# A change to a kernel

A Trainium2 kernel in raw Bass. Each change is traced through the code before it is run; then its result is given, and at the end why.

## The inputs

From the reference program:

~~~python
kernel_name = 'mk_adaln_attn_ffn_d1_seqx_r8_79da38'
~~~

The reference program's inputs, by name, type and shape:

~~~text
x: float32 [8, 128, 512]
itok_Bx16_0_63: int32 [8, 16]
itok_B_207_1644: int32 [8]
itok_B_1_14: int32 [8]
L0_cond_Wq: float32 [4096, 512]
L0_cond_Wk: float32 [1024, 512]
L0_cond_Wv: float32 [1024, 512]
L0_cond_Wo: float32 [512, 4096]
L0_cond_q_norm_w: float32 [128]
L0_cond_k_norm_w: float32 [128]
L0_cond_k_cache: float32 [64, 32, 8, 128]
L0_cond_v_cache: float32 [64, 32, 8, 128]
L0_attn_w_gate: float32 [1376, 512]
L0_attn_w_up: float32 [1376, 512]
L0_attn_w_down: float32 [512, 1376]
L0_cond2_weight: float32 [16, 512, 512]
L0_ffn_packed_w: int32 [131072]
L0_ffn_packed_b: int32 [256]
L0_ffn_scale_w: float32 []
L0_ffn_scale_b: float32 []
~~~

## The kernel

This version passes the check below. Parts that the changes do not touch are left out, as marked.

~~~python
import math
from contextlib import ExitStack
import concourse.bass as bass
from concourse import mybir
F32 = mybir.dt.float32
F32R = mybir.dt.float32r
BF16 = mybir.dt.bfloat16
I32 = mybir.dt.int32
U32 = mybir.dt.uint32
U16 = mybir.dt.uint16
ALU = mybir.AluOpType
ACT = mybir.ActivationFunctionType
P = 128
B, S, DM = 8, 128, 512
D, HQ, HK = 128, 32, 8
# ... lines 16 to 25 left out
STEPS = HK * B
# ... lines 27 to 29 left out
FI = 1376
DROP = FI // 2
FCH = [(i * P, min(P, FI - i * P)) for i in range((FI + P - 1) // P)]
# ... lines 33 to 37 left out
W_PIECES = [(slice(0, 2), slice(0, GQ)), (slice(2, NK), slice(0, GQ)), (slice(0, NK), slice(GQ, GW))]
WO_HALVES = [slice(0, REP // 2), slice(REP // 2, REP)]
ALL_BANKS = range(len(BANKS3))
LAST_BANK = len(BANKS3) - 1
# ... lines 42 to 46 left out
STEP_SIZES = (650.0, 900.0, 1200.0)
# ... lines 48 to 50 left out
ALL_ADDED = STEPS
TAIL = STEPS - 3
WG_FREE = (STEPS - 6, STEPS - 4, STEPS - 3, STEPS - 2)
FIRST = 3
# ... lines 55 to 65 left out
def wait(eng, sem, n):
    if n > 0:
        eng.wait_ge(sem, n)
def at_most(n):
    return min(n, STEPS)
def aligned(at):
    return -(-at // 32) * 32
def product3(pe, out, left, right, start, stop):
    pe.matmul(out, left[0], right[0], start=start, stop=False)
    pe.matmul(out, left[0], right[1], start=False, stop=False)
    return pe.matmul(out, left[1], right[0], start=False, stop=stop)
def adaln_attn_ffn(nc, xt, xn, lens, pages, ids, wqkv, wo, qw, kw, kc, vc, wg, wu, wd, wa, pw, pb, scales,
                   consts, out):
    with ExitStack() as whole:
        def semaphore(name):
            return whole.enter_context(nc.semaphore(name))
# ... lines 82 to 88 stand in the diff
        pages_in = semaphore("pages_in")
# ... lines 90 to 102 left out
        wo_lo_done = [semaphore(f"wo_lo_done{n}") for n in range(2)]
# ... lines 104 to 110 stand in the diff
        mask_done = semaphore("mask_done")
# ... lines 112 to 148 left out
        acc_added = semaphore("acc_added")
# ... lines 150 to 152 left out
        with ExitStack() as phase1:
            sb = tensors(phase1)
            ps = lambda name, n: phase1.enter_context(nc.psum_tensor(name, [P, n], F32))
# ... lines 156 to 224 left out
        wd_in = semaphore("wd_in")
        wa_in = semaphore("wa_in")
        xn_in = semaphore("xn_in")
        out_done = semaphore("out_done")
        wu_hi_done = semaphore("wu_hi_done")
# ... lines 230 to 236 stand in the diff
        upped = semaphore("upped")
        silu_done = semaphore("silu_done")
# ... lines 239 to 252 stand in the diff
        x1_turned = semaphore("x1_turned")
# ... lines 254 to 265 left out
        res_done = semaphore("res_done")
# ... lines 267 to 270 left out
        with ExitStack() as phase2:
            sb = tensors(phase2)
            ps = lambda name, n: phase2.enter_context(nc.psum_tensor(name, [P, n], F32))
            gu_ps = [ps(f"gu_ps{j}", 1536) for j in (1, 0)][::-1]
            turn2_ps, out_ps = ps("turn2_ps", 512), ps("out_ps", 512)
            NF = len(FCH)
            def placed(at):
                def place(name, shape, dt=F32, size=4):
                    here = nc.alloc_sbuf_tensor_at(name, [P, *shape], dt, offset=at[0])
                    at[0] = aligned(at[0] + math.prod(shape) * size)
                    return here
                return place
            def twice(at, name, shape):
                return [nc.alloc_sbuf_tensor_at(name + kind, [P, *shape], dt, offset=at)
                        for kind, dt in (("_raw", F32), ("_lo", F32R))]
            big = NK * FI * 4
            wg_raw, wg_lo = twice(weights_at, "wg", [NK, FI])
            wg_hi = nc.alloc_sbuf_tensor_at("wg_hi", [P, NK, FI], F32R, offset=weights_at + big)
            wu_raw, wu_lo = twice(weights_at + 2 * big, "wu", [NK, FI])
# ... lines 290 to 319 stand in the diff
            assert rest[0] <= small_at
            small = placed([phase1_end])
            scl = small("scl", [2])
            ids_sb = small("ids_sb", [B], I32)[0:1, :]
            sum_m = [small(f"sum_m{j}", [1]) for j in range(2)]
# ... lines 325 to 337 stand in the diff
            was = with_last(wa_sb, "wa", [NK, DM])
            assert last_at[0] <= weights_at + 2 * big
            turn_pss = [turn2_ps[:, :], gu_ps[0][:, 0:512]]
            out_pss = [out_ps[:, :], gu_ps[0][:, 512:1024]]
            HALVES = [slice(0, DM // 2), slice(DM // 2, DM)]
            down_last_ps = [gu_ps[0][:, 512:512 + DM // 2], gu_ps[1][:, 0:DM // 2]]
            turn_last_ps = [gu_ps[0][:, 0:DM // 2], gu_ps[1][:, 512:512 + DM // 2]]
            adapted_last_ps = [gu_ps[0][:, 1024:1024 + DM // 2], gu_ps[1][:, 1024:1024 + DM // 2]]
            def own(i):
# ... lines 347 to 355 stand in the diff
                def _(sp):
# ... lines 357 to 361 left out
                    for n, (ks, cols) in enumerate(W_PIECES):
                        sp.dma_start(w_raw[:, ks, cols], wqkv[0, :, ks, cols]).then_inc(w0_in[n], 16)
# ... lines 364 to 383 left out
                    sp.wait_ge(kv_projected, STEPS - B + 1)
                    sp.dma_start(wg_raw[:, 2:NK, :], wg[:, 2:NK, :]).then_inc(wg_in[1], 16)
                    sp.wait_ge(kv_projected, STEPS)
                    sp.dma_start(wu_raw[:, :, :], wu).then_inc(wu_in, 16)
# ... lines 388 to 398 stand in the diff
                        t = own(b)
# ... lines 400 to 405 left out
                        if not t:
                            wait(sp, res_done, b)
# ... lines 408 to 414 stand in the diff
                @block.gpsimd
                def _(pool):
# ... lines 417 to 421 left out
                    pool.tensor_scalar(idx[:, 0, :], pages_i[:, :], float(PSIZE * HK), cst[:, C_LANE:C_LANE + 1],
                                       ALU.mult, ALU.add).then_inc(idx_ready, 1)
# ... lines 424 to 453 left out
                    def norms(s, b):
                        wait(pool, squares_done, s + 1)
                        pool.tensor_tensor(ss_eps[:, :], ss[:, :], eps[:, :], ALU.add).then_inc(eps_added, 1)
# ... lines 457 to 460 left out
                    def step(s, b, g):
# ... lines 462 to 464 left out
                        if live(s + 3):
# ... lines 466 to 482 stand in the diff
# ... lines 483 to 486 left out
                        pool.tensor_tensor(x1s[t][:, :], x1s[t][:, :], xns[t][:, :], ALU.add).then_inc(x1_done, 1)
                    def add_bias(i):
                        t = own(i)
                        wait(pool, x1_done, i + 1)
                        pool.tensor_tensor(xns[t][:, :], x1s[t][:, :], bias[:, :], ALU.add).then_inc(x1b_done, 1)
# ... lines 492 to 496 left out
                    def add_int4(i):
# ... lines 498 to 512 stand in the diff
# ... lines 513 to 520 left out
                    def signed_weights():
                        lo, hi = slice(0, D // 2), slice(D // 2, D)
# ... lines 523 to 528 left out
                    def table(n, group, part):
# ... lines 530 to 533 left out
                        to = ((qa, qb), (ka, kb))[n][part]
# ... lines 535 to 554 left out
# ... lines 555 to 561 stand in the diff
                    last_tile(B - 1)
                @block.tensor
                def _(pe):
# ... lines 565 to 634 left out
                    def values(s, b, j):
                        if j == 0:
                            wait(pe, v_lo_done, s + 1)
                            if s == 0:
                                wait(pe, kv_copied, FIRST)
                        wait(pe, p_lo_done[j], s + 1)
                        at = (b + j) % 2
# ... lines 642 to 645 left out
                    def project_o(s, b, g):
# ... lines 647 to 653 stand in the diff
                            at = slice(h * P, (h + 1) * P)
                            last = product3(pe, proj_ps[:, :], (ot_hi[:, at], ot_lo[:, at]),
# ... lines 656 to 662 left out
                    def step(s, b, g):
# ... lines 664 to 731 left out
                    def front(i):
# ... lines 733 to 739 stand in the diff
                            last = pe.transpose(front_ps[i][:, k * P:(k + 1) * P], acc[:, i, k * P:(k + 1) * P], ident)
                        last.then_inc(c_turned, 1)
                    def products(j, w, bank, ks):
                        at, n = BANKS3[bank]
# ... lines 744 to 748 left out
                    def gate(i, bank, ks=range(NK)):
                        first, end = (1, 0) if i == 1 else (0, LAST_BANK)
# ... lines 751 to 772 left out
                    def turn_h(i, n):
# ... lines 774 to 813 stand in the diff
# ... lines 814 to 857 left out
                    def turn_y(i):
# ... lines 859 to 865 stand in the diff
# ... lines 866 to 874 left out
                    def second_tile(i):
# ... lines 876 to 878 left out
# ... lines 879 to 885 stand in the diff
# ... lines 886 to 970 left out
                def _(act):
# ... lines 972 to 1120 left out
                    def steps_ahead():
# ... lines 1122 to 1154 left out
                        split_x(4)
# ... lines 1156 to 1173 stand in the diff
                        wait(act, h_turned[n], i + 1)
# ... lines 1175 to 1185 stand in the diff
                        wait(act, downed, i + 1)
                        if i == 0:
                            act.wait_ge(unpacked, UNPACKED)
                        act.activation(x1s[t][:, :], out_pss[t], ACT.Copy).then_inc(down_copied, 1)
                    def copy_x1(i):
# ... lines 1191 to 1193 left out
                        act.activation(x1s[t][:, :], turn_pss[t], ACT.Copy).then_inc(x1_copied, 1)
                    def copy_y(i):
# ... lines 1196 to 1202 stand in the diff
                        wait(act, y_turned, i + 1)
                        act.activation(ys[t][:, :], turn_pss[t], ACT.Copy).then_inc(yt_copied, 1)
                        wait(act, yt_copied, i + 1)
                        act.activation(yt_his[t][:, :], ys[t][:, :], ACT.Copy).then_inc(yt_hi_done, 1)
                    def scale_int4(i):
                        t = own(i)
# ... lines 1209 to 1226 stand in the diff
                        act.activation(ys[1][:, at], adapted_last_ps[half], ACT.Copy).then_inc(y_copied, 1)
                    def round_y_last(half):
                        wait(act, y_turned, B + half)
                        at = HALVES[half]
                        act.activation(yt_his[1][:, at], turn_last_ps[half], ACT.Copy).then_inc(yt_hi_done, 1)
# ... lines 1232 to 1248 left out
                    act.activation(warm[:, :], eps[:, 0:1], ACT.Sin)
# ... lines 1250 to 1255 stand in the diff
                    for i in range(1, B - 1):
# ... lines 1257 to 1259 left out
                def _(dve):
# ... lines 1261 to 1265 left out
                    def split_w(g, n):
                        ks, cols = W_PIECES[n]
                        wait(dve, w_hi_done[n], g + 1)
                        dve.tensor_tensor(w_lo[:, ks, cols], w_raw[:, ks, cols], w_hi[:, ks, cols].bitcast(F32),
                                          ALU.subtract).then_inc(w_lo_done[n], 1)
# ... lines 1271 to 1277 left out
                    lo, hi = slice(0, D // 2), slice(D // 2, D)
# ... lines 1279 to 1285 stand in the diff
                        wait(dve, ropeq_done, s)
# ... lines 1287 to 1292 left out
                    def add_q(s, b):
                        wait(dve, ropeq_parts, s + 1)
                        dve.tensor_tensor(rot_q[:, b % 2, :, :], rot_q[:, b % 2, :, :], rot_b[:, 0:REP, :], ALU.add)\
                            .then_inc(ropeq_done, 1)
# ... lines 1297 to 1303 stand in the diff
                        wait(dve, kv_copied, s + 1)
# ... lines 1305 to 1357 left out
                    def split_probs(s, b, j):
                        wait(dve, p_hi_done[j], s + 1)
                        at = (b + j) % 2
# ... lines 1361 to 1366 left out
                    def add_up(s, b):
# ... lines 1368 to 1374 left out
                        added.then_inc(acc_added, 1)
                    def tables(n, group):
# ... lines 1377 to 1382 left out
                        dve.scalar_tensor_tensor(ta[:, bs, lo], cosines[:, bs, :], factor, w_of(lo), ALU.mult, ALU.mult)
# ... lines 1384 to 1390 stand in the diff
                                          ALU.subtract).then_inc(xt_lo_done, 1)
# ... lines 1392 to 1419 left out
                    def step(s, b):
# ... lines 1421 to 1426 left out
                        normalise(s + 1, b1, (1,))
# ... lines 1428 to 1433 stand in the diff
                        split_new_k(s + 2)
# ... lines 1435 to 1440 stand in the diff
# ... lines 1441 to 1532 left out
                    def second_late_step(s, b):
# ... lines 1534 to 1538 left out
                        pick_guess(0, 2)
# ... lines 1540 to 1545 stand in the diff
                    def split_gate(s, slot):
                        piece = WG_LO_AT.get(s, (None, None))[slot]
                        if piece is not None:
                            k, half = piece // 2, piece % 2
                            at = slice(half * (FI // 2), (half + 1) * (FI // 2))
# ... lines 1551 to 1561 left out
                    def then(instruction):
                        picks[0] += 1
                        instruction.then_inc(picked, 1)
# ... lines 1565 to 1599 stand in the diff
                        after()
# ... lines 1601 to 1606 left out
                        after()
# ... lines 1608 to 1618 stand in the diff
                        dve.wait_ge(upped, i + 1)
# ... lines 1620 to 1626 stand in the diff
# ... lines 1627 to 1629 left out
# ... lines 1630 to 1646 stand in the diff
                                after()
                                then(dve.tensor_tensor(found[:, :], found[:, :], taken[:, :], ALU.bitwise_or))
                                if bit:
                                    after()
# ... lines 1651 to 1657 stand in the diff
                            after()
                            then(dve.tensor_tensor_scan(rank, equal, equal, 0.0, ALU.add, ALU.bypass))
                            after()
                            then(dve.scalar_tensor_tensor(equal, rank, room[:, :], equal, ALU.is_gt, ALU.mult))
# ... lines 1662 to 1668 stand in the diff
                        dve.wait_ge(xn_last_in, 16)
                        wait(dve, downed, B + half)
                        dve.tensor_tensor(x1s[1][:, at], down_last_ps[half], xns[1][:, at], ALU.add)\
                            .then_inc(x1_last_done, 1)
                    def copy_x1_last(half):
                        wait(dve, x1_turned, B + half)
                        dve.tensor_copy(x1t_last[:, HALVES[half]], turn_last_ps[half]).then_inc(x1_last_copied, 1)
                    def split_y_last(half):
                        at = HALVES[half]
# ... lines 1678 to 1724 left out
                    for s in range(TAIL + 1):
# ... lines 1726 to 1732 left out
                        else:
                            step(s, b)
# ... lines 1735 to 1747 stand in the diff
# ... lines 1748 to 1783 left out
        wd=np.asarray(L0_attn_w_down).T,
# ... lines 1785 to 1797 left out
~~~

## The check

Each version is built for the chip and then run in the instruction-level simulator with its race detector on. The run must end, and the outputs must be finite and agree with the reference within bounds. A version can fail by a data race, a semaphore race, a deadlock, NaN or inf, wrong values, a read of memory that it has not written, or a refusal by the build. The simulator fills memory that was never written with NaN and refuses most reads of bytes that still belong to an earlier tile.

## Change 1, to the kernel above

~~~diff
--- before.py
+++ after.py
@@ -82,7 +82,9 @@
         def tensors(stack):
             return lambda name, shape, dt=F32: stack.enter_context(nc.sbuf_tensor(name, shape, dt))
         sb = tensors(whole)
+        acc_at = aligned(nc.sbuf_base)
         acc = sb("acc", [P, B, DM])
+        assert nc.sbuf_base == acc_at + B * DM * 4
         cst = sb("cst", [P, C_KEY])
         ident = cst[:, C_ID:C_ID + P]
         const_in = semaphore("const_in")
@@ -104,7 +106,7 @@
         setup_dve = semaphore("setup_dve")
         setup_pool = semaphore("setup_pool")
         sines_done = semaphore("sines_done")
-        tables_done = [semaphore(f"tables_done{n}") for n in range(2)]
+        tables_done = semaphore("tables_done")
         pool_tables_done = [semaphore(f"pool_tables_done{n}") for n in range(2)]
         filled = semaphore("filled")
         signed_done = semaphore("signed_done")
@@ -230,7 +232,6 @@
         wu_lo_done = semaphore("wu_lo_done")
         unpacked = semaphore("unpacked")
         c_turned = semaphore("c_turned")
-        ct_copied = semaphore("ct_copied")
         ct_hi_done = semaphore("ct_hi_done")
         ct_lo_done = semaphore("ct_lo_done")
         gated = semaphore("gated")
@@ -239,14 +240,16 @@
         abs_done = semaphore("abs_done")
         picked = semaphore("picked")
         cleared = semaphore("cleared")
-        flag_done = semaphore("flag_done")
-        flag_turned = semaphore("flag_turned")
         flag_ready = semaphore("flag_ready")
         held_dve = semaphore("held_dve")
         su_done = semaphore("su_done")
         h_done = semaphore("h_done")
         h_turned = [semaphore(f"h_turned{n}") for n in range(3)]
         h_copied = [semaphore(f"h_copied{n}") for n in range(3)]
+        h_lo_done = semaphore("h_lo_done")
+        wd_end_in = semaphore("wd_end_in")
+        wd_hi_done = semaphore("wd_hi_done")
+        wd_lo_done = semaphore("wd_lo_done")
         downed = semaphore("downed")
         down_copied = semaphore("down_copied")
         x1_done = semaphore("x1_done")
@@ -290,30 +293,35 @@
             wu_hi = nc.alloc_sbuf_tensor_at("wu_hi", [P, NK, FI], F32R, offset=weights_at + 3 * big)
             rest = [rest_at]
             place = placed(rest)
-            c_sb = place("c_sb", [DM])
             ct_hi, ct_lo = [None, None], [None, None]
             for j in range(2):
                 ct_hi[j] = place(f"ct_hi{j}", [DM], F32R)
                 ct_lo[j] = place(f"ct_lo{j}", [DM], F32R)
             s_sb0 = place("s_sb0", [FI])
-            m_sb0 = place("m_sb0", [FI])
-            junk = place("junk", [FI], BF16, 2)
-            h_sb0 = place("h_sb0", [FI])
+            m_sb = place("m_sb", [FI])
+            w_sb = place("w_sb", [FI])
+            junk = w_sb[:, FI // 2:FI].bitcast(BF16)
+            wd_raw, wd_lo = twice(rest[0], "wd", [NF - 1, DM])
+            rest[0] += (NF - 1) * DM * 4
+            packed_at = rest[0]
+            y = place("y", [DM])
+            x1 = place("x1", [DM])
+            ht_at = rest[0]
+            ht_raw = place("ht_raw", [NF, S])
+            ht_hi = nc.alloc_sbuf_tensor_at("ht_hi", [P, NF, S], F32R, offset=ht_at)
             wf_i = nc.alloc_sbuf_tensor_at("wf_i", [P, 2, 2, DM], I32, offset=rest[0])
             wf = place("wf", [2, 2, DM], F32R)
             bias_i = nc.alloc_sbuf_tensor_at("bias_i", [P, DM // 2, 2], I32, offset=rest[0])
             bias = place("bias", [DM])
-            ht_at = rest[0]
-            ht = place("ht", [NF, S])
-            y = place("y", [DM])
-            x1 = place("x1", [DM])
-            m_sb = [m_sb0, place("m_sb1", [FI])]
+            ht_lo = place("ht_lo", [NF, S], F32R)
             s_sb = [s_sb0, place("s_sb1", [FI])]
             xn_sb = place("xn_sb", [DM])
             wa_sb = place("wa_sb", [NK, DM])
             yt_hi, yt_lo = place("yt_hi", [DM], F32R), place("yt_lo", [DM], F32R)
-            wd_sb = place("wd_sb", [NF, DM])
-            h_sb = [h_sb0, place("h_sb1", [FI])]
+            wd_end_raw, wd_end_lo = twice(rest[0], "wd_end", [1, DM])
+            rest[0] += DM * 4
+            wd_hi_own = place("wd_hi_own", [6, DM], F32R)
+            wd_hi_acc = nc.alloc_sbuf_tensor_at("wd_hi_acc", [P, 5, DM], F32R, offset=acc_at)
             tried, found, taken = (place(n, [1], I32) for n in ("tried", "found", "taken"))
             top, chosen, many_turned = place("top", [TOP]), place("chosen", [TOP]), place("many_turned", [32])
             any_many = place("any_many", [1], I32)
@@ -325,13 +333,21 @@
             edge, count, slope, room, reach = (small(n, [1]) for n in ("edge", "count", "slope", "room", "reach"))
             many = small("many", [32])
             warm = small("warm", [1])
+            WD_PARTS = [slice(4, 8), slice(8, NF - 1), slice(0, 4)]
+            def wd_places(c):
+                if c == NF - 1:
+                    return wd_end_raw[:, 0, :], wd_hi_acc[:, 4, :], wd_end_lo[:, 0, :]
+                return wd_raw[:, c, :], wd_hi_acc[:, c, :] if c < 4 else wd_hi_own[:, c - 4, :], wd_lo[:, c, :]
+            def split_down(i, c):
+                return i >= (1 if c < 4 else 2 if c == NF - 1 else 0)
             HT_JOBS = [FCH[0:4], FCH[4:8], FCH[8:]]
             ALL_JOBS = range(len(HT_JOBS))
             last_at = [weights_at]
             place_last = placed(last_at)
             def with_last(t, name, shape, dt=F32):
                 return [t, place_last(name + "_last", shape, dt)]
-            hts = with_last(ht, "ht", [NF, S])
+            ht_his = with_last(ht_hi, "ht_hi", [NF, S], F32R)
+            ht_los = with_last(ht_lo, "ht_lo", [NF, S], F32R)
             xns, x1s, ys = (with_last(t, n, [DM]) for t, n in ((xn_sb, "xn"), (x1, "x1"), (y, "y")))
             x1t_last = place_last("x1t_last", [DM])
             yt_his, yt_los = (with_last(t, n, [DM], F32R) for t, n in ((yt_hi, "yt_hi"), (yt_lo, "yt_lo")))
@@ -347,9 +363,8 @@
                 return int(i == B - 1)
             def h_ps(i, n):
                 return (out_pss if n == 1 else turn_pss)[own(i)]
-            packed_at = ht_at + NF * S * 4
             pw_sb = nc.alloc_sbuf_tensor_at("pw_sb", [P, 2, DM], I32, offset=packed_at)[:, :, :]
-            pb_sb = ht[:, 0:2, :].rearrange("p c t -> p (c t)").bitcast(I32)
+            pb_sb = ht_raw[:, 0:2, :].rearrange("p c t -> p (c t)").bitcast(I32)
             front_ps = [proj_ps] * 2 + [turn2_ps] * (B - 2)
             with nc.Block() as block:
                 @block.sync
@@ -388,11 +403,11 @@
                     sp.wait_ge(p_turned[NJ - 1], STEPS - 1)
                     sp.dma_start(pw_sb, pw).then_inc(packed_in, 16)
                     sp.dma_start(pb_sb, pb).then_inc(packed_in, 16)
+                    sp.dma_start(wd_raw[:, :, :],
+                                 wd[0:(NF - 1) * P, :].rearrange("(c p) n -> p c n", p=P)).then_inc(wd_in, 16)
                     last = FCH[-1][1]
                     sp.wait_ge(acc_added, ALL_ADDED)
-                    sp.dma_start(wd_sb[:, 0:NF - 1, :],
-                                 wd[0:(NF - 1) * P, :].rearrange("(c p) n -> p c n", p=P)).then_inc(wd_in, 16)
-                    sp.dma_start(wd_sb[0:last, NF - 1, :], wd[(NF - 1) * P:FI, :]).then_inc(wd_in, 16)
+                    sp.dma_start(wd_end_raw[0:last, 0, :], wd[(NF - 1) * P:FI, :]).then_inc(wd_end_in, 16)
                     sp.wait_ge(scales_in, 2 * 16)
                     for b in range(B):
                         adapter = sp.value_load(ids_sb[:, b:b + 1], min_val=0, max_val=wa.shape[0] - 1)
@@ -408,7 +423,7 @@
                         sp.dma_start(xns[t][:, :], xn[b * S:(b + 1) * S, :]).then_inc(xn_last_in if t else xn_in, 16)
                         if b:
                             sp.wait_ge(res_done, b)
-                            sp.dma_start(out[(b - 1) * S:b * S, :], acc[:, b - 1, :]).then_inc(out_done, 16)
+                            sp.dma_start(out[(b - 1) * S:b * S, :], y[:, :]).then_inc(out_done, 16)
                     sp.wait_ge(res_last_done, 1)
                     sp.dma_start(out[(B - 1) * S:B * S, :], acc[:, B - 1, :]).then_inc(out_done, 16)
                     sp.wait_ge(out_done, B * 16)
@@ -466,17 +481,10 @@
                             gather_k(s + 3, b3, g + (b + 3) // B)
                         if s < 4:
                             table(s // 2, 2, s % 2)
-                        if s == STEPS - 3:
-                            for i in range(2):
-                                front(i)
                         if live(s + 1):
                             split_v(s + 1, b1)
                         if live(s + 3):
                             norms(s + 3, b3)
-                    def front(i):
-                        wait(pool, ct_hi_done, i + 1)
-                        pool.tensor_tensor(ct_lo[i % 2][:, :], c_sb[:, :], ct_hi[i % 2][:, :].bitcast(F32), ALU.subtract)\
-                            .then_inc(ct_lo_done, 1)
                     def add_x(i):
                         t = own(i)
                         wait(pool, down_copied, i + 1)
@@ -498,15 +506,13 @@
                         t = own(i)
                         wait(pool, int4_scaled, i + 1)
                         wait(pool, x1b_done, i + 1)
-                        pool.tensor_tensor(acc[:, i, :], ys[t][:, :], xns[t][:, :], ALU.add).then_inc(res_done, 1)
+                        pool.tensor_tensor(ys[t][:, :], ys[t][:, :], xns[t][:, :], ALU.add).then_inc(res_done, 1)
                     def tile(i):
                         if i > 1:
                             y_lo(i - 2)
                             add_int4(i - 2)
                         add_x(i - 1)
                         add_bias(i - 1)
-                        if i + 2 < B:
-                            front(i + 2)
                     def add_bias_last():
                         wait(pool, x1_last_done, len(HALVES))
                         pool.tensor_tensor(xns[1][:, :], x1s[1][:, :], bias[:, :], ALU.add).then_inc(x1b_done, 1)
@@ -555,7 +561,6 @@
                     for s in range(STEPS):
                         step(s, s % B, s // B)
                     pool.drain()
-                    front(2)
                     pool.wait_ge(unpacked, UNPACKED)
                     for i in range(1, B - 1):
                         tile(i)
@@ -647,7 +652,7 @@
                         wait(pe, kv_copied, at_most(s + 4))
                         wait(pe, o_lo_done, s + 1)
                         if s == TAIL:
-                            wait(pe, ct_copied, 2)
+                            wait(pe, ct_lo_done, 2)
                         for h in range(REP):
                             if b == 0 and h % 2 == 0:
                                 wait(pe, wo_lo_done[h // 2], g + 1)
@@ -733,7 +738,7 @@
                         if i < 2:
                             wait(pe, kv_copied, STEPS)
                             wait(pe, acc_added, TAIL)
-                            wait(pe, ct_copied, i)
+                            wait(pe, ct_lo_done, i)
                         elif i == 2:
                             wait(pe, max_done[REP - 1], STEPS)
                         for k in range(NK):
@@ -774,40 +779,50 @@
                         if n == 0:
                             wait(pe, h_done, i + 1)
                             if i == 0:
-                                wait(pe, ct_copied, 3)
+                                wait(pe, ct_lo_done, 3)
                             elif not own(i):
                                 wait(pe, yt_copied, i)
                         elif n == 1:
                             if not own(i):
                                 wait(pe, int4_scaled, i)
                         else:
-                            wait(pe, h_copied[0], i + 1)
+                            h_ready(i, 0)
                         to = h_ps(i, n)
                         for m, (at, width) in enumerate(HT_JOBS[n]):
-                            last = pe.transpose(to[0:width, m * P:(m + 1) * P], h_sb[i % 2][:, at:at + width], ident)
+                            last = pe.transpose(to[0:width, m * P:(m + 1) * P], s_sb[i % 2][:, at:at + width], ident)
                         last.then_inc(h_turned[n], 1)
+                    def h_ready(i, n):
+                        if n == 0:
+                            wait(pe, h_copied[0], 1)
+                        wait(pe, h_lo_done, 3 * i + n)
+                        if n == 2 and not split_down(i, NF - 1):
+                            wait(pe, h_copied[2], i + 1)
+                    def down_products(i, to, cols):
+                        t = own(i)
+                        for c in range(NF):
+                            width, first, end = FCH[c][1], c == 0, c == NF - 1
+                            raw, hi, lo = (w[0:width, cols] for w in wd_places(c))
+                            if c == 0:
+                                h_ready(i, 0)
+                                h_ready(i, 1)
+                            elif c == 8:
+                                h_ready(i, 2)
+                            if i == 0 and c in (4, 8):
+                                pe.wait_ge(wd_lo_done, 1 if c == 4 else 2)
+                            elif i == 1 and first:
+                                pe.wait_ge(wd_lo_done, 3)
+                            elif i == 2 and end:
+                                pe.wait_ge(wd_lo_done, 4)
+                            if split_down(i, c):
+                                last = product3(pe, to, (ht_his[t][0:width, c, :], ht_los[t][0:width, c, :]), (hi, lo),
+                                                first, end)
+                            else:
+                                last = pe.matmul(to, ht_raw[0:width, c, :], raw, start=first, stop=end)
+                        last.then_inc(downed, 1)
                     def down(i):
-                        for c in range(NF):
-                            width = FCH[c][1]
-                            if c == 0:
-                                wait(pe, h_copied[0], i + 1)
-                                wait(pe, h_copied[1], i + 1)
-                            elif c == 8:
-                                wait(pe, h_copied[2], i + 1)
-                            last = pe.matmul(out_ps[:, :], ht[0:width, c, :], wd_sb[0:width, c, :],
-                                             start=(c == 0), stop=(c == NF - 1))
-                        last.then_inc(downed, 1)
+                        down_products(i, out_ps[:, :], slice(0, DM))
                     def down_last(half):
-                        for c in range(NF):
-                            width = FCH[c][1]
-                            if c == 0:
-                                wait(pe, h_copied[0], B)
-                                wait(pe, h_copied[1], B)
-                            elif c == 8:
-                                wait(pe, h_copied[2], B)
-                            last = pe.matmul(down_last_ps[half], hts[1][0:width, c, :],
-                                             wd_sb[0:width, c, HALVES[half]], start=(c == 0), stop=(c == NF - 1))
-                        last.then_inc(downed, 1)
+                        down_products(B - 1, down_last_ps[half], HALVES[half])
                     def turn_x1_last(half):
                         wait(pe, x1_last_done, half + 1)
                         for r in range(2):
@@ -859,7 +874,7 @@
                         t = own(i)
                         wait(pe, y_copied, i + 1)
                         if i + 3 < B:
-                            wait(pe, ct_copied, i + 4)
+                            wait(pe, ct_lo_done, i + 4)
                         split = ys[t][:, :].rearrange("p (a q r) -> p a r q", a=2, r=2)
                         for c in range(NK):
                             last = pe.transpose(turn_pss[t][:, c * P:(c + 1) * P], split[:, c // 2, c % 2, :], ident)
@@ -879,7 +894,8 @@
                         up(i, 2)
                         for n in ALL_JOBS:
                             turn_h(i - 1, n)
-                        pe.wait_ge(wd_in, 2 * 16)
+                        pe.wait_ge(wd_in, 16)
+                        pe.wait_ge(wd_end_in, 16)
                         down(i - 1)
                         gate(i + 1, 1)
                         turn_x1(i - 1)
@@ -1156,18 +1172,31 @@
                         hide_keys(3)
                     def front(i):
                         wait(act, c_turned, i + 1)
-                        wait(act, ct_lo_done, i)
-                        act.activation(c_sb[:, :], front_ps[i][:, :], ACT.Copy).then_inc(ct_copied, 1)
-                        wait(act, ct_copied, i + 1)
-                        act.activation(ct_hi[i % 2][:, :], c_sb[:, :], ACT.Copy).then_inc(ct_hi_done, 1)
+                        act.activation(ct_hi[i % 2][:, :], front_ps[i][:, :], ACT.Copy).then_inc(ct_hi_done, 1)
                     def silu(i):
                         wait(act, gated, i + 1)
-                        wait(act, h_done, i - 1)
+                        wait(act, h_turned[2], i - 1)
                         act.activation(s_sb[i % 2][:, :], gu_ps[i % 2][:, 0:FI], ACT.Silu).then_inc(silu_done, 1)
                     def magnitudes(i):
                         wait(act, silu_done, i + 1)
-                        act.activation(m_sb[i % 2][:, :], s_sb[i % 2][:, :], ACT.Abs, accum_out=sum_m[i % 2][:, :])\
+                        wait(act, h_done, i)
+                        act.activation(m_sb[:, :], s_sb[i % 2][:, :], ACT.Abs, accum_out=sum_m[i % 2][:, :])\
                             .then_inc(abs_done, 1)
+                    def split_wd(n):
+                        act.wait_ge(wd_in, 16)
+                        act.wait_ge(acc_added, ALL_ADDED)
+                        at = WD_PARTS[n]
+                        if n == 2:
+                            act.wait_ge(c_turned, 4)
+                            to = wd_hi_acc[:, 0:4, :]
+                        else:
+                            to = wd_hi_own[:, at.start - 4:at.stop - 4, :]
+                        act.activation(to, wd_raw[:, at, :], ACT.Copy).then_inc(wd_hi_done, 1)
+                    def split_wd_end():
+                        raw, hi, _ = (w[0:FCH[-1][1], :] for w in wd_places(NF - 1))
+                        act.wait_ge(wd_end_in, 16)
+                        act.wait_ge(c_turned, 5)
+                        act.activation(hi, raw, ACT.Copy).then_inc(wd_hi_done, 1)
                     def copy_h(i, n):
                         t = own(i)
                         job, c, to = HT_JOBS[n], 4 * n, h_ps(i, n)
@@ -1175,11 +1204,14 @@
                         if i == 0:
                             act.wait_ge(unpacked, BIAS_READ)
                         full = sum(width == P for _, width in job)
-                        last = act.activation(hts[t][:, c:c + full, :].rearrange("p c t -> p (c t)"),
+                        into = ht_his[t] if split_down(i, c) else ht_raw
+                        last = act.activation(into[:, c:c + full, :].rearrange("p c t -> p (c t)"),
                                               to[:, 0:full * P], ACT.Copy)
-                        for m in range(full, len(job)):
-                            width = job[m][1]
-                            last = act.activation(hts[t][0:width, c + m, :], to[0:width, m * P:(m + 1) * P], ACT.Copy)
+                        if full < len(job):
+                            width = job[full][1]
+                            into = ht_his[t] if split_down(i, c + full) else ht_raw
+                            last = act.activation(into[0:width, c + full, :], to[0:width, full * P:(full + 1) * P],
+                                                  ACT.Copy)
                         last.then_inc(h_copied[n], 1)
                     def copy_down(i):
                         t = own(i)
@@ -1196,7 +1228,7 @@
                         t = own(i)
                         wait(act, adapted, i + 1)
                         if not t:
-                            wait(act, res_done, i)
+                            wait(act, out_done, i * 16)
                         act.activation(ys[t][:, :], out_pss[t], ACT.Copy).then_inc(y_copied, 1)
                     def split_y(i):
                         t = own(i)
@@ -1209,18 +1241,27 @@
                         wait(act, int4_done, i + 1)
                         act.activation(ys[t][:, :], out_pss[t], ACT.Copy, scale=scl[:, 0:1]).then_inc(int4_scaled, 1)
                     def tile(i):
+                        if i > 2:
+                            split_y(i - 2)
                         if i > 1:
-                            split_y(i - 2)
+                            if i == 2:
+                                split_wd(2)
+                            if i == 3:
+                                split_wd_end()
                             scale_int4(i - 2)
                         for n in ALL_JOBS:
                             copy_h(i - 1, n)
                         copy_down(i - 1)
                         copy_x1(i - 1)
                         silu(i + 1)
-                        magnitudes(i + 1)
+                        if i > 1:
+                            magnitudes(i + 1)
                         copy_y(i - 1)
                         if i + 2 < B:
                             front(i + 2)
+                        if i == 1:
+                            split_y(0)
+                            magnitudes(2)
                     def copy_y_last(half):
                         wait(act, adapted, B + half)
                         at = HALVES[half]
@@ -1250,6 +1291,8 @@
                     steps_ahead()
                     for s in range(STEPS):
                         step(s, s % B, s // B)
+                    split_wd(1)
+                    split_wd(0)
                     silu(1)
                     magnitudes(1)
                     act.wait_ge(scales_in, 2 * 16)
@@ -1279,7 +1322,7 @@
                     def rotate_q(s, b):
                         if s < B:
                             if s < 2 * FIRST:
-                                dve.wait_ge(tables_done[0], s // FIRST + 1)
+                                dve.wait_ge(tables_done, 1 if s < FIRST else 3)
                             else:
                                 dve.wait_ge(pool_tables_done[0], 2)
                         wait(dve, q_copied, s + 1)
@@ -1297,7 +1340,7 @@
                     def rotate_k(s, b):
                         if s < B:
                             if s < FIRST:
-                                dve.wait_ge(tables_done[1], 1)
+                                dve.wait_ge(tables_done, 2)
                             else:
                                 dve.wait_ge(pool_tables_done[1], s // FIRST * 2)
                         wait(dve, kn_turned, s)
@@ -1384,7 +1427,7 @@
                         dve.scalar_tensor_tensor(ta[:, bs, hi], cosines[:, bs, :], factor, w_of(hi), ALU.mult, ALU.mult)
                         dve.scalar_tensor_tensor(tb[:, bs, lo], sines[:, bs, :], -factor, w_of(hi), ALU.mult, ALU.mult)
                         dve.scalar_tensor_tensor(tb[:, bs, hi], sines[:, bs, :], factor, w_of(lo), ALU.mult, ALU.mult)\
-                            .then_inc(tables_done[n], 1)
+                            .then_inc(tables_done, 1)
                     def split_x(b):
                         dve.wait_ge(xt_hi_done, b + 1)
                         dve.tensor_tensor(xt_lo[:, b, :, :], x_raw[:, b, :, :], xt_hi[:, b, :, :].bitcast(F32),
@@ -1428,6 +1471,8 @@
                         split_probs(s, b, 4)
                         normalise(s + 1, b1, (2,))
                         split_gate(s, 0)
+                        if s == TAIL:
+                            split_c(0)
                         split_cached_k(s + 2)
                         normalise(s + 1, b1, (3,))
                         split_q(s + 2)
@@ -1435,6 +1480,8 @@
                         if live(s + 3):
                             rotate_q(s + 3, b3)
                         split_o(s)
+                        if s == TAIL:
+                            split_c(1)
                         maxima(s + 2, b2, (0, 1))
                         split_probs(s + 1, b1, 0)
                         if live(s + 3):
@@ -1540,6 +1587,7 @@
                         split_probs(s, b, 4)
                         unpack(0)
                         split_o(s)
+                        split_c(2)
                         times_up(0)
                         pick_near(0)
                         add_up(s, b)
@@ -1565,35 +1613,84 @@
                     def after():
                         if picks[0]:
                             dve.wait_ge(picked, picks[0])
-                    def below(m, threshold):
-                        return dve.tensor_scalar(junk[:, :], m[:, :], threshold, None, ALU.is_lt, ALU.add,
+                    def below(threshold):
+                        return dve.tensor_scalar(junk, m_sb[:, :], threshold, None, ALU.is_lt, ALU.add,
                                                  accum_out=count[:, :])
+                    def split_c(i):
+                        wait(dve, ct_hi_done, i + 1)
+                        dve.tensor_tensor(ct_lo[i % 2][:, :], front_ps[i][:, :], ct_hi[i % 2][:, :].bitcast(F32),
+                                          ALU.subtract).then_inc(ct_lo_done, 1)
+                    def split_h(i, n):
+                        t = own(i)
+                        job, c, to = HT_JOBS[n], 4 * n, h_ps(i, n)
+                        dve.wait_ge(h_copied[n], i + 1)
+                        full = sum(width == P for _, width in job)
+                        last = dve.tensor_tensor(ht_los[t][:, c:c + full, :].rearrange("p c t -> p (c t)"),
+                                                 to[:, 0:full * P],
+                                                 ht_his[t][:, c:c + full, :].rearrange("p c t -> p (c t)").bitcast(F32),
+                                                 ALU.subtract)
+                        if full < len(job) and split_down(i, c + full):
+                            width = job[full][1]
+                            last = dve.tensor_tensor(ht_los[t][0:width, c + full, :],
+                                                     to[0:width, full * P:(full + 1) * P],
+                                                     ht_his[t][0:width, c + full, :].bitcast(F32), ALU.subtract)
+                        last.then_inc(h_lo_done, 1)
+                    def split_wd(n):
+                        at = WD_PARTS[n]
+                        dve.wait_ge(wd_hi_done, (2, 1, 3)[n])
+                        if n == 2:
+                            dve.wait_ge(downed, 1)
+                            hi = wd_hi_acc[:, 0:4, :]
+                        else:
+                            hi = wd_hi_own[:, at.start - 4:at.stop - 4, :]
+                        dve.tensor_tensor(wd_lo[:, at, :], wd_raw[:, at, :], hi.bitcast(F32), ALU.subtract)\
+                            .then_inc(wd_lo_done, 1)
+                    def split_wd_end():
+                        raw, hi, lo = (w[0:FCH[-1][1], :] for w in wd_places(NF - 1))
+                        dve.wait_ge(wd_hi_done, 4)
+                        dve.wait_ge(downed, 2)
+                        dve.tensor_tensor(lo, raw, hi.bitcast(F32), ALU.subtract).then_inc(wd_lo_done, 1)
                     def pick(i):
-                        for guess in range(len(STEP_SIZES)):
-                            pick_guess(i, guess)
+                        pick_guess(i, 0)
+                        if i > 2 and i + 1 < B:
+                            split_c(i + 1)
+                        pick_guess(i, 1)
+                        pick_guess(i, 2)
+                        if i == 2:
+                            split_h(1, 0)
+                            split_wd(2)
+                            split_h(1, 1)
+                            split_h(1, 2)
+                        if i == 3:
+                            split_wd_end()
                         pick_near(i)
+                        if i > 2:
+                            split_h(i - 1, 0)
                         pick_edge(i)
+                        if i > 2:
+                            split_h(i - 1, 1)
+                            split_h(i - 1, 2)
                     def pick_guess(i, guess):
-                        m, step = m_sb[i % 2], STEP_SIZES[guess]
+                        step = STEP_SIZES[guess]
                         if guess == 0:
                             dve.wait_ge(abs_done, i + 1)
-                            wait(dve, h_turned[2], i - 1)
                             wait(dve, h_done, i)
                             after()
                             then(dve.tensor_scalar(edge[:, :], sum_m[i % 2][:, :], MEDIAN_OF_MEAN / FI, None, ALU.mult))
                         after()
                         then(dve.tensor_scalar(slope[:, :], edge[:, :], -1.0 / step, None, ALU.mult))
-                        then(below(m, edge[:, :]))
+                        then(below(edge[:, :]))
                         after()
                         then(dve.scalar_tensor_tensor(edge[:, :], count[:, :], -(step + DROP + AIM), slope[:, :],
                                                       ALU.add, ALU.mult))
                     def pick_near(i):
-                        m, w = m_sb[i % 2], h_sb[i % 2]
                         after()
-                        then(below(m, edge[:, :]))
-                        then(dve.scalar_tensor_tensor(w[:, :], m[:, :], edge[:, :], m[:, :], ALU.is_lt, ALU.mult))
+                        then(below(edge[:, :]))
+                        after()
+                        then(dve.scalar_tensor_tensor(w_sb[:, :], m_sb[:, :], edge[:, :], m_sb[:, :],
+                                                      ALU.is_lt, ALU.mult))
                     def pick_edge(i):
-                        w = h_sb[i % 2]
+                        w = w_sb
                         after()
                         then(dve.tensor_scalar(room[:, :], count[:, :], 0.5 - DROP, None, ALU.add))
                         then(dve.max(top[:, 0:8], w[:, :]))
@@ -1608,11 +1705,11 @@
                         then(dve.tensor_scalar(chosen[:, 0:TOP - 1], top[:, 0:TOP - 1], edge[:, :], None,
                                                ALU.is_gt, ALU.add, accum_out=reach[:, :]))
                         after()
-                        dve.scalar_tensor_tensor(many[:, 0:1], reach[:, :], 0.5, room[:, :],
-                                                 ALU.add, ALU.not_equal).then_inc(flag_done, 1)
-                        dve.wait_ge(flag_done, i + 1)
-                        dve.transpose(many_turned[:, :], many[:, :]).then_inc(flag_turned, 1)
-                        dve.wait_ge(flag_turned, i + 1)
+                        then(dve.scalar_tensor_tensor(many[:, 0:1], reach[:, :], 0.5, room[:, :],
+                                                      ALU.add, ALU.not_equal))
+                        after()
+                        then(dve.transpose(many_turned[:, :], many[:, :]))
+                        after()
                         dve.tensor_reduce(any_many[:, :], many_turned[:, :], mybir.AxisListType.X, ALU.max)\
                             .then_inc(flag_ready, 1)
                     def times_up(i):
@@ -1620,7 +1717,7 @@
                         dve.tensor_tensor(s_sb[i % 2][:, :], gu_ps[i % 2][:, 0:FI], s_sb[i % 2][:, :], ALU.mult)\
                             .then_inc(su_done, 1)
                     def drop_lower_half(i):
-                        m, su, h = m_sb[i % 2], s_sb[i % 2], h_sb[i % 2]
+                        m, su = m_sb, s_sb[i % 2]
                         dve.wait_ge(flag_ready, i + 1)
                         dve.sem_inc(held_dve, 1)
                         blocks = [dve.value_load(any_many[q:q + 1, 0:1], min_val=0, max_val=1)
@@ -1630,17 +1727,17 @@
                         start = picks[0]
                         with dve.If(blocks[0] + blocks[1] + blocks[2] + blocks[3] < 1):
                             dve.sem_inc(picked, GENERAL_LINKS)
-                            dve.scalar_tensor_tensor(h[:, :], m[:, :], edge[:, :], su[:, :], ALU.is_gt, ALU.mult)\
+                            dve.scalar_tensor_tensor(su[:, :], m[:, :], edge[:, :], su[:, :], ALU.is_gt, ALU.mult)\
                                 .then_inc(h_done, 1)
                         with dve.Else():
-                            equal, rank, kept = (h[:, 0:FI // 2].bitcast(BF16), h[:, FI // 2:FI].bitcast(U16),
-                                                 junk[:, :])
+                            equal, rank, kept = (w_sb[:, 0:FI // 2].bitcast(BF16), w_sb[:, FI // 2:FI].bitcast(U16),
+                                                 junk)
                             found_f = found[:, :].bitcast(F32)
                             dve.memset(found[:, :], 0)
                             then(dve.memset(tried[:, :], 1 << 30))
                             for bit in range(30, -1, -1):
                                 after()
-                                then(below(m, tried[:, :].bitcast(F32)))
+                                then(below(tried[:, :].bitcast(F32)))
                                 after()
                                 then(dve.tensor_scalar(taken[:, :], count[:, :], DROP - 0.5, 2.0 ** bit,
                                                        ALU.is_lt, ALU.mult))
@@ -1651,7 +1748,7 @@
                                     then(dve.tensor_scalar(tried[:, :], found[:, :], 1 << (bit - 1), None,
                                                            ALU.bitwise_or))
                             after()
-                            then(below(m, found_f))
+                            then(below(found_f))
                             after()
                             then(dve.tensor_scalar(room[:, :], count[:, :], -1.0, float(DROP), ALU.mult, ALU.add))
                             then(dve.tensor_scalar(equal, m[:, :], found_f, None, ALU.is_equal))
@@ -1662,7 +1759,7 @@
                             after()
                             then(dve.scalar_tensor_tensor(kept, m[:, :], found_f, equal, ALU.is_gt, ALU.max))
                             after()
-                            dve.tensor_tensor(h[:, :], kept, su[:, :], ALU.mult).then_inc(h_done, 1)
+                            dve.tensor_tensor(su[:, :], kept, su[:, :], ALU.mult).then_inc(h_done, 1)
                         assert picks[0] == start + GENERAL_LINKS
                     def add_x_last(half):
                         at = HALVES[half]
@@ -1735,13 +1832,21 @@
                     first_late_step(TAIL + 1, B - 2)
                     second_late_step(TAIL + 2, B - 1)
                     pick_edge(0)
+                    split_wd(1)
                     drop_lower_half(0)
+                    split_wd(0)
+                    split_h(0, 1)
+                    split_h(0, 2)
                     unpack(1)
                     unpack_bias()
                     for i in range(1, B):
                         pick(i)
                         times_up(i)
+                        if i == 1:
+                            split_c(3)
                         drop_lower_half(i)
+                    for n in ALL_JOBS:
+                        split_h(B - 1, n)
                     for half in range(2):
                         add_x_last(half)
                         copy_x1_last(half)
~~~

### Trace

1. The hunks in order.
- `acc_at` records the address of `acc`. `tables_done` becomes one semaphore.
- `ct_copied`, `flag_done` and `flag_turned` go; `h_lo_done`, `wd_end_in`, `wd_hi_done` and `wd_lo_done` arrive.
- Layout: `c_sb`, `m_sb1`, `h_sb0` and `h_sb1` go. `w_sb` arrives with `junk` in its upper half, with `wd_raw/wd_lo`, `ht_raw/ht_hi`, `ht_lo`, `wd_end`, `wd_hi_own`, and `wd_hi_acc` over `acc`.
- SP: the `wd` load moves earlier; outputs 0 to 6 leave from `y`.
- Pool: `front` goes; `add_int4` writes `ys[t]`.
- PE: waits move to `ct_lo_done`; `turn_h` reads `s_sb`; `down` uses `product3` for split chunks.
- ACT: `front` writes `ct_hi` only; `split_wd`, `split_wd_end` and a changed tile order arrive.
- DVE: `split_c`, `split_h` and the `wd` splits arrive; picking uses one `m_sb` and `w_sb`; h is formed in place in `s_sb`; the main order changes.

2. Does `wd_hi_acc` destroy live residual data? It covers acc rows 0..4 (5 × 2048 bytes). Rows 0..3 are written in ACT `split_wd(2)` after `c_turned` 4, so transposes of tiles 0..3 have completed. Row 4 is written after `c_turned` 5. The last output reads `acc[:, B - 1, :]`, row 7, outside. Outputs 0..6 now leave from `y`. Closed for the printed accesses.

3. Is `y` reused under an output DMA? `copy_y(i)` waits `out_done` at i*16. Output i-1 is issued after `res_done` i, and output i needs `copy_y(i)`, which itself waited for i full outputs. Only one output from `y` is in flight, so the count cannot be filled by another DMA. For i=1 the wait is 16; for i=6 it is 96; tile 7 has its own `ys[1]`. Closed.

4. `junk = w_sb[:, FI // 2:FI].bitcast(BF16)` has 688*4 = 2752 bytes, which is 1376 bf16 elements. `pick_near` now puts `after()` between `below` and the write of `w_sb`. In the general path, `equal` is the lower half, `rank` and `kept` the upper. `rank` is last read by the operation before `kept`, with `after()` between. The final product reads `kept` and writes `su` elementwise in place. Closed.

5. Single `m_sb`: `magnitudes(i)` waits `h_done` i, so `drop_lower_half(i-1)` has finished reading it. `silu(i)` waits `h_turned[2]` i-1, the last PE read of that `s_sb` slot. Closed. The flag links now count in `picked`, each followed by `after()`, and `flag_ready` still guards the loads. Closed.

6. Single `tables_done`: waits are 1 for q with s<3, 3 for q with s=3..5, and 2 for k with s<3. All increments visible come from DVE `tables`, on one in-order queue. The order of the calls is left out, so whether value 2 means the k table is not settled here; nothing printed contradicts it.

7. Counts of `h_lo_done`. Tile 0 runs `split_h(0,1)` and `split_h(0,2)`, giving 2. `h_ready(0,1)` waits 1 and `h_ready(0,2)` waits 2. Tile 1 gives 3, 4, 5 against waits 3, 4, 5. Tile 7 gives 21, 22, 23 against 21, 22, 23. Chunk 10 for tiles 0 and 1 is unsplit and guarded by `h_copied[2]`. `wd_lo_done` order is part 1 (chunks 8,9), part 0 (4..7), part 2 (0..3), end. PE waits 1 at c=4 in tile 0, although chunks 4..7 belong to `WD_PARTS[0]`.

8. Correction of that last reading: `WD_PARTS = [slice(4, 8), slice(8, NF - 1), slice(0, 4)]`, and DVE runs `split_wd(1)` first. So value 1 covers chunks 8,9, while PE at c=4 needs 4..7, whose split gives value 2. Is it covered another way? Before c=0, `h_ready(0,1)` waits `h_lo_done` 1. That increment is from `split_h(0,1)`, issued on DVE after `split_wd(0)`. The Trainium skill's PSUM page states that the VectorE queue is strict FIFO, so the later completion follows the earlier one. The data order holds, though the label at c=4 is weak. This closes as ordering by the queue; a race detector that credits only semaphores would be a residual risk.

9. Tile 0 on three engines. DVE's printed order is now `pick_edge(0)`, `split_wd(1)`, `drop_lower_half(0)`, `split_wd(0)`, `split_h(0, 1)`, `split_h(0, 2)`, `unpack(1)`, `unpack_bias()`.
ACT runs `split_wd(1)` then `split_wd(0)`, giving `wd_hi_done` 1 and 2. Both need `acc_added` ALL_ADDED, which the last DVE `add_up` gave before. Then `silu(1)`, and `magnitudes(1)` waits `h_done` 1, which `drop_lower_half(0)` gives. So far it moves.

10. Next, DVE enters `split_h(0, 1)`: `dve.wait_ge(h_copied[n], i + 1)`, that is, `h_copied[1]` >= 1. Who gives it? ACT `copy_h(0, 1)`, which holds `if i == 0: act.wait_ge(unpacked, BIAS_READ)`. Who takes `unpacked` to `BIAS_READ`? `pb_sb` still aliases `ht_raw[:, 0:2, :]`, and the wait protects it from `copy_h`, so the count named `BIAS_READ` stands for the read of `pb_sb`. The printed reader by name is `unpack_bias()`, on DVE after both `split_h` calls. DVE waits for ACT, ACT waits for DVE's later instruction.
Before the change DVE ran straight from `drop_lower_half(0)` into `unpack(1)` and `unpack_bias()`, so the ACT wait was met. The bodies of `unpack` and `unpack_bias` and the value of `BIAS_READ` are left out. If the packed bias were read already before `drop_lower_half(0)`, the cycle would open, but the printed late step names only `unpack(0)`.

11. Are the other new orders cyclic? ACT tile(1): `front(3)` precedes `split_y(0)`. PE `turn_y(0)` waits `ct_lo_done` 4 from DVE `split_c(3)`, which waits `front(3)`. `split_c(3)` comes before `drop_lower_half(1)` and after `times_up(1)`. No cycle. In `pick(2)`, `split_h(1, 0)` needs ACT tile(2) `copy_h(1, 0)`, after `split_wd(2)` with `c_turned` 4. `magnitudes(2)` was issued at the end of tile(1). DVE `split_wd(2)` waits `downed` 1, from PE `down(0)`. `magnitudes(3)` waits `h_done` 3, after `pick(2)`; ACT had issued the copies earlier. No cycle. `pick(3)` needs `front(4)` from the end of ACT tile(2), whose `copy_y(1)` depends on splits made in `pick(2)`. No cycle.

12. Layout against phase 1: relative to `rest_at`, `wd_raw` spans 24704 to 45184, `pw_sb` 45184 to 49280, `pb_sb` 49280 to 50304, and `wf_i` 54912 to 63104. Formerly `wf_i` lay at 29504 and `pb_sb` at 39744. The early loads and `unpack(0)` now touch addresses whose phase 1 owners are left out, and `wd_raw` now waits only for `p_turned`. This is a possible race, not shown by printed lines.

13. Weighing: the cycle of step 10 does not depend on the schedule if `BIAS_READ` is reached in `unpack_bias()`, as its name and place indicate. It ranks above the possible overlap of step 12 and the weak label of step 8. The forecast is a stall with DVE at `h_copied[1]` >= 1 and ACT at `unpacked` >= `BIAS_READ`, with PE then waiting in `down(0)`.

Verdict before the run: it deadlocks (chance of passing: 27 in 100).

### Result

The version passed the check. It also gave the right result on a Trainium2 chip.

## Why change 1 passed

A near version failed with a semaphore race:

~~~text
SemaphoreRace: SP (I-193) increments semaphore 205:wd_in from 16 to 32 and is not ordered after Activation (I-15927)'s wait for it >= 16, which can be met by SP (I-191) (incremented it to 16) and also by this update: on hardware the wait may pass after either.
~~~

From that version to this one (the hunks that bear on the fault; 3 others are left out):

~~~diff
--- before.py
+++ after.py
@@ -248,4 +248,5 @@
         h_copied = [semaphore(f"h_copied{n}") for n in range(3)]
         h_lo_done = semaphore("h_lo_done")
+        wd_end_in = semaphore("wd_end_in")
         wd_hi_done = semaphore("wd_hi_done")
         wd_lo_done = semaphore("wd_lo_done")
@@ -407,5 +408,5 @@
                     last = FCH[-1][1]
                     sp.wait_ge(acc_added, ALL_ADDED)
-                    sp.dma_start(wd_end_raw[0:last, 0, :], wd[(NF - 1) * P:FI, :]).then_inc(wd_in, 16)
+                    sp.dma_start(wd_end_raw[0:last, 0, :], wd[(NF - 1) * P:FI, :]).then_inc(wd_end_in, 16)
                     sp.wait_ge(scales_in, 2 * 16)
                     for b in range(B):
@@ -894,5 +895,6 @@
                         for n in ALL_JOBS:
                             turn_h(i - 1, n)
-                        pe.wait_ge(wd_in, 2 * 16)
+                        pe.wait_ge(wd_in, 16)
+                        pe.wait_ge(wd_end_in, 16)
                         down(i - 1)
                         gate(i + 1, 1)
@@ -1193,5 +1195,5 @@
                     def split_wd_end():
                         raw, hi, _ = (w[0:FCH[-1][1], :] for w in wd_places(NF - 1))
-                        act.wait_ge(wd_in, 2 * 16)
+                        act.wait_ge(wd_end_in, 16)
                         act.wait_ge(c_turned, 5)
                         act.activation(hi, raw, ACT.Copy).then_inc(wd_hi_done, 1)
~~~

The easiest place to break was the arrival of the down weights. SP now issues the large `wd_raw` load early, and ACT `split_wd` waits for it alone with `act.wait_ge(wd_in, 16)`. The small end load follows later on the same engine.

In the near version the end load also incremented `wd_in`. The message names SP I-193 raising it from 16 to 32 and Activation I-15927 waiting for 16. Nothing put that wait, or the increment by I-191, before I-193, so either load could meet it.

The passing version gives the end load `.then_inc(wd_end_in, 16)`. `wd_in` now has one incrementer and a final value of 16. ACT `split_wd_end` waits for `wd_end_in`, and PE waits for both before `down`.

The message states the rule. The Trainium skill's DMA page supports it for hardware: a DMA's 16 comes from engines that finish independently, so two DMAs in flight on one semaphore can fill an intermediate count before the first has landed.

The kernel before the change also shared `wd_in`, but its printed wait was PE's `pe.wait_ge(wd_in, 2 * 16)`, the full total, which needs both loads. The near version was stopped by the checker; its effect on a chip was not run.

The trace in hindsight. The forecast was wrong. Step 10 failed: it took `act.wait_ge(unpacked, BIAS_READ)` to be met only inside `unpack_bias()`, going by the names. The pass shows that the count is reached without any instruction behind DVE's `split_h(0, 1)`. The printed code has two thresholds, `BIAS_READ` in `copy_h` and `UNPACKED` in `copy_down`, and it calls `unpack(0)` before `pick_edge(0)`. It ties neither threshold to `unpack_bias()`, so the cycle was never established, yet step 13 ranked it first. Step 13 also misplaced PE in its own forecast: `copy_h(0, 0)` holds the same `BIAS_READ` wait, so ACT would have stopped there and PE in `turn_h(0, 2)`, where `h_ready(0, 0)` waits for `h_copied[0]`, before `down(0)`.

No step after step 1 visited `wd_in` and `wd_end_in`. Listing their increments and waits would have shown one 16 on each and closed the real risk.

Step 8's ordering argument holds: `split_h(0, 1)` follows `split_wd(0)` on DVE, and `h_ready(0, 1)` waits for it. Its doubt about the detector did not come true. The possible race of step 12 was not reported in the passing version either; its byte offsets recount correctly.

To carry over. When a change adds a wait for the first of two DMAs that share a semaphore, check that the second increment is ordered after that wait or after the first increment, or has its own semaphore. Treat a cycle that depends on an unprinted threshold as possible only.
